# A change to a kernel

A Trainium2 kernel in Tile. Each change is traced through the code before it is run; then its result is given, and at the end why.

## The inputs

From the reference program:

~~~python
kernel_name = 'mk_sandwich_d1_jaxref_r2_b403cd'
_drawn_inputs = setup_inputs
def setup_inputs(seed: int=0):
    np.random.seed(seed)
    _w = jnp.asarray
    def _L0_attn_setup():
        import jax, jax.numpy as jnp
        import numpy as np
        H = 16
        W = 64
        NEG = -1000000000.0
        def _neighborhood(t, nb):
            tp = jnp.pad(t, ((0, 0), (W, W), (0, 0), (0, 0)))
            idx = jnp.arange(nb)[:, None] * W + jnp.arange(3 * W)[None, :]
            return tp[:, idx]
        key = jax.random.key(seed)
        k0, k1, k2 = jax.random.split(key, 3)
        B, N, C = (2, 2048, 512)
        x = jax.random.normal(k0, (B, N, C), dtype=jnp.float32)
        w_qkv = jax.random.normal(k1, (C, 3 * C), dtype=jnp.float32) * 0.02
        w_out = jax.random.normal(k2, (C, C), dtype=jnp.float32) * 0.02
        b_out = jnp.zeros((C,), dtype=jnp.float32)
        return {'x': x, 'w_qkv': w_qkv, 'w_out': w_out, 'b_out': b_out}
    _L0_attn_in = _L0_attn_setup()
    def _L0_ffn_setup():
        import jax, jax.numpy as jnp
        import numpy as np
        B, N, D = (4, 1024, 512)
        SPARSITY = 0.01
        key = jax.random.key(seed)
        k1, k2, k3 = jax.random.split(key, 3)
        x = jax.random.normal(k1, (B, N, D), dtype=jnp.float32)
        spatial = jax.random.normal(k2, (D, D), dtype=jnp.float32) * 0.02
        freq = jnp.fft.fft(spatial, axis=-1)
        k = int(D * SPARSITY)
        mag = jnp.abs(freq)
        kth = jax.lax.top_k(mag, k)[0][:, -1:]
        w_sparse = jnp.where(mag >= kth, freq, 0.0 + 0j)
        bias = jax.random.normal(k3, (D,), dtype=jnp.float32) * 0.01
        return {'x': x, 'w_freq_real': jnp.real(w_sparse).astype(jnp.float32), 'w_freq_imag': jnp.imag(w_sparse).astype(jnp.float32), 'bias': bias}
    _L0_ffn_in = _L0_ffn_setup()
    _d = {'L0_attn_x': _L0_attn_in['x'], 'L0_attn_w_qkv': _L0_attn_in['w_qkv'], 'L0_attn_w_out': _L0_attn_in['w_out'], 'L0_attn_b_out': _L0_attn_in['b_out'], 'L0_ffn_w_freq_real': _L0_ffn_in['w_freq_real'], 'L0_ffn_w_freq_imag': _L0_ffn_in['w_freq_imag'], 'L0_ffn_bias': _L0_ffn_in['bias']}
    _x0 = _d['L0_attn_x']
    _d['L0_attn_x'] = jax.random.normal(jax.random.fold_in(jax.random.key(seed), 1), (2, 8192, 512), dtype=_x0.dtype)
    del _x0
    return _d
def setup_inputs(seed=0):
    import zlib
    import numpy as np
    out = dict(_drawn_inputs(seed))
    spreads = {'L0_attn_b_out': (0.0, 0.1)}
    factors = {'L0_ffn_bias': 8.0}
    for name, (base, spread) in spreads.items():
        noise = np.random.default_rng([zlib.crc32(name.encode()), seed]).standard_normal(out[name].shape)
        drawn = base * np.exp(spread * noise) if base else spread * noise
        out[name] = jnp.asarray(drawn.astype(out[name].dtype))
    for name, factor in factors.items():
        out[name] = (out[name] * factor).astype(out[name].dtype)
    return out
~~~

## The kernel

This version passes the check below. Parts that the changes do not touch are left out, as marked.

~~~python
import math
from collections import defaultdict
from contextlib import ExitStack
import numpy as np
import concourse.bass as bass
import concourse.tile as tile
from concourse import mybir
from concourse.masks import make_identity
from concourse._compat import with_exitstack
F32 = mybir.dt.float32
F32R = mybir.dt.float32r
AF = mybir.ActivationFunctionType
ALU = mybir.AluOpType
AX = mybir.AxisListType
P = 128
H = 16
W = 64
HALF = W // 2
EPS = 1e-5
MASKED = -1e30
LOWEST = -3e38
TB = 512
NB = TB // P
WIN = P + W
# ... lines 25 to 41 left out
):
    nc = tc.nc
    B, N, C = x.shape
    DH = C // H
    KC = C // P
    R = P // DH
    NCHUNK = N // TB
    NG = N // W
    SCALE = DH**-0.5
    BACK = P - HALF
    HK = 2 * P + W
    KG = NG + HK
    KW = 2 * (NG + HK)
    const = ctx.enter_context(tc.tile_pool(name="const", bufs=1))
    dram = ctx.enter_context(tc.tile_pool(name="dram", bufs=1, space=bass.MemoryType.DRAM))
    ident = const.tile([P, P], F32, name="ident")
    make_identity(nc, ident)
    identr = const.tile([P, P], F32R, name="identr")
    nc.vector.tensor_copy(identr, ident)
    neghalf = const.tile([P, NB], F32, name="neghalf")
    nc.gpsimd.memset(neghalf, -0.5)
    qkd = [[dram.tile([R, 4, DH, N], F32, name=f"qkd_{b}_{c}") for c in range(KC)] for b in range(B)]
    kgd = [dram.tile([KC, R, 2, DH, NG], F32, name=f"kgd_{b}") for b in range(B)]
    vd = [dram.tile([N, C], F32, name=f"vd_{b}") for b in range(B)]
    td = [dram.tile([TB, C], F32, name=f"td_{k}") for k in range(B * NCHUNK)]
    wfd = dram.tile([2, C, C], F32, name="wfd")
    wod = dram.tile([2, C, C], F32, name="wod")
    def passes(ps, pairs, start=True, stop=True):
        terms = []
        for (wh, wl), (mh, ml) in pairs:
            terms += [(wh, mh), (wh, ml), (wl, mh)]
        for i, (w, m) in enumerate(terms):
            nc.tensor.matmul(ps, w, m, start=start and i == 0, stop=stop and i == len(terms) - 1)
    def mean_rstd(pool, mv, n, name):
        r = pool.tile([P, NB], F32, tag="rstd", name=f"rstd_{name}", bufs=6)
        nc.gpsimd.tensor_scalar_add(r[:, :n], mv[:, :, 1], EPS)
        nc.gpsimd.tensor_tensor(r[:, :n], r[:, :n], neghalf[:, :n], ALU.pow)
        return r
    def stats(pool, mv, src, name):
        bs = pool.tile([P, 6], F32, tag="bs", name=f"bs_{name}", bufs=4)
        nc.vector.bn_stats(bs, src)
        nc.vector.bn_aggr(mv, bs)
    order = [(b, n) for b in range(B) for n in range(NCHUNK)]
    NK = len(order)
    units = [(b, n, c) for b, n in order for c in range(KC)]
    NU = len(units)
# ... lines 88 to 91 left out
    ps_s = early_ps.enter_context(tc.tile_pool(name="ps_s", bufs=3, space=bass.MemoryType.PSUM))
    ks, qbufs = [], []
    fixed, QS, MX = {}, {}, {}
    def inside(u):
        return 0 <= u < NU
    def key_tile(pool, c):
        k = pool.tile([P, R, KW], F32R, name=f"ks_{c}")
        ks.append(k)
        if c < KC - 1:
            key_rows(c, 0, R)
    def key_rows(c, r, m):
        rows = ks[0][96:P, 0, :] if c else fixed["fold"][96:P, :]
        nc.vector.tensor_copy(ks[c][96:P, r : r + m], rows.unsqueeze(1).to_broadcast([P - 96, m, KW]))
    def query_tile(pool, i):
        q = pool.tile([P, R, TB], F32R, name=f"qs_{i}")
        nc.gpsimd.memset(q[96:P].bitcast(F32), 0.0)
        qbufs.append(q)
    def early_tiles(kp, c):
        if c < 0:
            mask = fixed["mask"] = kp.tile([P, 3, WIN], F32, name="mask")
            nc.sync.dma_start(out=mask, in_=masks.rearrange("v q k -> q v k"))
            fixed["fold"] = fixed["rows"].tile([P, KW], F32, name="fold_f", bufs=1)
            nc.sync.dma_start(out=fixed["fold"][96:P, :], in_=fold)
            return
        key_tile(kp, c)
        query_tile(kp, c)
    def load_unit(u, g):
# ... lines 119 to 121 left out
        qs = QS[u] = qbufs[u % len(qbufs)]
        lo, hi = n * TB - HALF, (n + 1) * TB + HALF
        if g == 0:
            if lo < 0:
                nc.gpsimd.memset(ks[c][0:96, :, NG : NG + HALF].bitcast(F32), 0.0)
            if hi > N:
                nc.gpsimd.memset(ks[c][0:96, :, KW - HALF : KW].bitcast(F32), 0.0)
        def heads(d, i, m):
            return d[:, i : i + m].rearrange("r i d t -> (i d) r t")
        def load(rows, i, m):
            rows = slice(rows, rows + m * DH)
            if i < 2:
                nc.sync.dma_start(out=qs[rows].bitcast(F32), in_=heads(qkd[b][c][:, :, :, n * TB : (n + 1) * TB], i, m))
                return
            for at, t0 in ((NG, lo), (KG + NG, hi - HK)):
                a, z = max(t0, 0), min(t0 + HK, N)
                nc.sync.dma_start(
                    out=ks[c][rows, :, at + a - t0 : at + z - t0].bitcast(F32),
                    in_=heads(qkd[b][c][:, :, :, a:z], i, m),
                )
                if n == 0:
                    nc.sync.dma_start(out=ks[c][rows, :, at - NG : at].bitcast(F32), in_=heads(kgd[b][c], i - 2, m))
        if g == 0:
            load(0, 0, 2)
        elif g == 1:
            load(DH, 2, 2)
        else:
            if u < 3:
                load(2 * DH, 0, 1)
            load(0, 2, 1)
    def repeat(u):
        qs = QS[u]
        nc.scalar.copy(qs[2 * DH : 3 * DH], qs[0:DH])
    pending = []
    def scores(u, i):
        b, n, c = units[u]
        j, r = divmod(i, R)
        if i == 0:
            MX[u] = fixed["wk"].tile([P, NB, 2, R], F32, tag="mx", name=f"mx_{u}", bufs=3)
        mx = MX[u]
        ps = ps_s.tile([P, NB, P], F32, tag="s", name=f"s_{u}_{i}").rearrange("p j q -> p (j q)")
        k, q = ks[c][0:96, r, :], QS[u][0:96, r, j * P : (j + 1) * P]
        at, w, g, l = ((0, P + WIN, 0, P), (KG - WIN, P + WIN, WIN, 0), (KG, P + WIN, 0, P), (KG - W, 2 * WIN, W, WIN))[j]
        if j == NB - 1:
            both = bass.AP(tensor=k.tensor, offset=k.offset + at, ap=[k.ap[0], [KW - WIN - at, 2], [1, WIN]])
            nc.tensor.matmul(ps[:, 0:w].rearrange("p (i w) -> p i w", i=2), q, both, start=True, stop=True)
        else:
            nc.tensor.matmul(ps[:, 0:w], q, k[:, at : at + w], start=True, stop=True)
        pending.append(lambda: score_maxima(u, i, mx, ps[:, g : g + NG], ps[:, l : l + WIN]))
    def score_maxima(u, i, mx, far, near):
        b, n, c = units[u]
        j, r = divmod(i, R)
        nc.vector.tensor_reduce(mx[:, j, 0, r : r + 1], far, AX.X, ALU.max)
        variant = 0 if n == 0 and j == 0 else 2 if n == NCHUNK - 1 and j == NB - 1 else 1
        junk = fixed["wk"].tile([P, WIN], F32, tag="junk", name=f"junk_{u}_{i}", bufs=1)
        nc.vector.tensor_tensor_reduce(
            junk, near, fixed["mask"][:, variant, :], 1.0, LOWEST, ALU.add, ALU.max, mx[:, j, 1, r : r + 1]
        )
    def negate(u):
        mx = MX.pop(u)
        mm = fixed["wk"].tile([P, NB, 2, 2 * R], F32R, tag="mm", name=f"mm_{u}")
        flat = mx.rearrange("p j g r -> p j (g r)")
        nc.scalar.mul(mm[:, :, 0], flat, -1.0)
        nc.gpsimd.tensor_tensor(mm[:, :, 1], flat, mm[:, :, 0], ALU.add)
        MX[u] = mm
    def maxima(u):
        mm = MX.pop(u)
        pool, tag = (ps_s, "s") if u == 0 else (fixed["ps_n"], "n")
        pm = pool.tile([P, NB, P], F32, tag=tag, name=f"pm_{u}")[0 : NB * 4 * R, 0]
        nc.tensor.matmul(pm, mm.rearrange("p j i k -> p (j i k)"), identr, start=True, stop=True)
        mr = fixed["rows"].tile([P, TB], F32R, tag="v", name=f"mr_{u}")[0 : NB * 4 * R, 0:P]
        nc.scalar.copy(mr, pm)
        MX[u] = mr
    def store_maxima(u):
        md = dram.tile([4 * R, TB], F32, tag="md", name=f"md_{u}", bufs=3)
        nc.sync.dma_start(out=md.rearrange("k (j q) -> j k q", q=P), in_=MX.pop(u).bitcast(F32))
        MX[u] = md
    def fold_maxima(u):
        nc.sync.dma_start(
            out=QS[u][96 : 96 + 4].bitcast(F32), in_=MX.pop(u).rearrange("(k r) t -> k r t", r=R)
        )
    with ExitStack() as cx:
        wp = cx.enter_context(tc.tile_pool(name="wp", bufs=1))
        ld = cx.enter_context(tc.tile_pool(name="ld", bufs=2))
        lt = cx.enter_context(tc.tile_pool(name="lt", bufs=2))
        ps_t = cx.enter_context(tc.tile_pool(name="ps_t", bufs=1, space=bass.MemoryType.PSUM))
        ps_m = cx.enter_context(tc.tile_pool(name="ps_m", bufs=4, space=bass.MemoryType.PSUM))
        wh = wp.tile([P, KC, 3 * C], F32R, name="wh")
        wl = wp.tile([P, KC, 3 * C], F32R, name="wl")
        xs, raw, spread, xT, kgs = {}, {}, {}, {}, {}
        def load_x(k):
            if k < NK:
                b, n = order[k]
                xs[k] = ld.tile([P, NB, C], F32, tag="x", name=f"x_{k}", bufs=1)
                nc.sync.dma_start(
                    out=xs[k], in_=x[b, n * TB : (n + 1) * TB, :].rearrange("(j p) c -> p j c", p=P)
                )
        def load_xt(k):
            if k < NK:
                b, n = order[k]
                raw[k] = ld.tile([P, KC, TB], F32, tag="xt", name=f"xt_{k}")
                nc.sync.dma_start(
                    out=raw[k], in_=xt[b, :, n * TB : (n + 1) * TB].rearrange("(k p) t -> p k t", p=P)
                )
        def moments(k):
            st = {}
            def measure(j):
                if j == 0:
                    st["mv"] = ld.tile([P, NB, 2], F32, tag="mv", name=f"mv_{k}")
                stats(ld, st["mv"][:, j], xs[k][:, j], f"x{k}_{j}")
            def finish():
                if k > 0:
                    load_x(k + 1)
                both = st["both"] = ld.tile([P, 2, NB], F32, tag="both", name=f"both_{k}")
                nc.gpsimd.tensor_copy(both[:, 0], st["mv"][:, :, 0])
                nc.gpsimd.tensor_scalar_add(both[:, 1], st["mv"][:, :, 1], EPS)
                nc.gpsimd.tensor_tensor(both[:, 1], both[:, 1], neghalf, ALU.pow)
            def turn():
                pt = ps_t.tile([P, P], F32, tag="t", name=f"pt_{k}")[0 : 2 * NB]
                nc.tensor.transpose(pt, st["both"].rearrange("p i j -> p (i j)"), ident)
                row = ld.tile([2 * NB, P], F32, tag="row", name=f"row_{k}", bufs=1)
                nc.scalar.copy(row, pt)
                rowd = st["rowd"] = dram.tile([2, TB], F32, tag="rowd", name=f"rowd_{k}", bufs=2)
                nc.sync.dma_start(out=rowd.rearrange("i (j t) -> (i j) t", t=P), in_=row)
            def fetch():
                spread[k] = ld.tile([P, 2, TB], F32, tag="spread", name=f"spread_{k}", bufs=1)
                nc.sync.dma_start(out=spread[k], in_=st["rowd"].partition_broadcast(P))
            return [lambda j=j: measure(j) for j in range(NB)] + [finish, turn, fetch]
        def normalize(k, kc):
            t, (mean, r) = raw[k][:, kc], (spread[k][:, i] for i in range(2))
            nc.vector.tensor_tensor(t, t, mean, ALU.subtract)
            nc.gpsimd.tensor_tensor(t, t, r, ALU.mult)
        def split_tokens(k, kc):
            if kc == 0:
                xT[k] = [lt.tile([P, KC, TB], F32R, tag=f"xT{i}", name=f"xT{i}_{k}") for i in range(2)]
            t = raw[k][:, kc]
            hi, lo = (a[:, kc] for a in xT[k])
            nc.scalar.copy(hi, t)
            nc.vector.tensor_tensor(lo, t, hi, ALU.subtract)
            if kc == KC - 1 and k > 0:
                load_xt(k + 2)
        second = moments(1)
        with tc.tile_pool(name="setup", bufs=1, side="right") as sp:
            HC = C // 2
            KH = HC // P
            def load(src, name):
                t = sp.tile(list(src.shape), F32, name=name)
                nc.sync.dma_start(out=t, in_=src)
                return t
            def halves(ap):
                return ap.rearrange("(t p) o -> p t o", p=P)
            def split(src, name):
                hi = sp.tile(list(src.shape), F32R, name=f"{name}_h")
                lo = sp.tile(list(src.shape), F32R, name=f"{name}_l")
                nc.scalar.copy(hi, src)
                nc.vector.tensor_tensor(lo, src, hi, ALU.subtract)
                return hi, lo
            spare = []
            def folded(which, ops):
                q = [load(halves(quads[which, i]), f"quad_{which}_{i}") for i in (0, 3, 1, 2)]
                first, s, d = ops
                nc.vector.tensor_tensor(q[0], q[0], q[1], first)
                nc.vector.tensor_tensor(q[2], q[2], q[3], first)
                nc.vector.tensor_tensor(q[1], q[s[0]], q[s[1]], s[2])
                nc.vector.tensor_tensor(q[3], q[d[0]], q[d[1]], d[2])
                spare.extend((q[0], q[2]))
                return q[1], q[3]
# ... lines 289 to 302 left out
            )
            def product(ps, terms, cols, start=True, stop=True):
                passes(
                    ps,
                    [
                        ((a[0][:, k, cols], a[1][:, k, cols]), (f[0][:, k], f[1][:, k]))
                        for a, f in terms
                        for k in range(KH)
                    ],
                    start,
                    stop,
                )
            pieces = {}
            def load_weights(i, c):
                cols = slice(i * C + c * P, i * C + (c + 1) * P)
                t = pieces[i, c] = sp.tile([P, KC, P], F32, tag="raw", name=f"w_{i}_{c}", bufs=6)
                nc.sync.dma_start(out=t, in_=w_qkv[:, cols].rearrange("(k p) o -> p k o", p=P))
            def split_weights(i, c):
                t = pieces[i, c]
                cols = slice(i * C + c * P, i * C + (c + 1) * P)
                nc.scalar.copy(wh[:, :, cols], t)
                nc.vector.tensor_tensor(wl[:, :, cols], t, wh[:, :, cols], ALU.subtract)
# ... lines 325 to 329 left out
            def weights(i):
                split_weights(*parts[i])
                if i + 6 < len(parts):
                    load_weights(*parts[i + 6])
# ... lines 334 to 352 left out
            sums = [sp.tile([P, KH, C], F32R, name=f"sum_{i}") for i in range(4)]
            def stage(i, c):
                pa = ps_m.tile([P, C], F32, tag="mm", name=f"pa_{c}_{i}")
                return pa, i, c
            def add(at, a, f, first):
                pa, _, c = at
                product(pa, [(a, f)], slice(c * P, (c + 1) * P), first, not first)
            def take(at):
                pa, i, c = at
                hi, lo = sums[2 * i][:, c], sums[2 * i + 1][:, c]
                nc.scalar.copy(hi, pa)
                nc.vector.tensor_tensor(lo, pa, hi, ALU.subtract)
                for step in todo.pop(0):
                    step()
# ... lines 367 to 373 left out
            for d in range(KC):
                cols = slice(d * P, (d + 1) * P)
                pm = ps_m.tile([P, C], F32, tag="mm", name=f"pm_{d}")
                product(pm, [(sums[0:2], cos), (sums[2:4], sin)], cols)
                if d % 3:
                    m = [t.rearrange("p k o -> p (k o)").bitcast(F32R) for t in spare[2 * d - 2 : 2 * d]]
                else:
                    m = [sp.tile([P, C], F32R, tag=f"wf{i}", name=f"wf{i}_{d}") for i in range(2)]
                nc.scalar.mul(m[0], pm, 1.0 / C)
                nc.vector.scalar_tensor_tensor(m[1], pm, 1.0 / C, m[0], ALU.mult, ALU.subtract)
                for i in range(2):
                    nc.sync.dma_start(out=wfd[i, d * P : (d + 1) * P, :], in_=m[i].bitcast(F32))
                for step in todo.pop(0):
                    step()
        kpe = early.enter_context(tc.tile_pool(name="kpe", bufs=1, side="right"))
        fixed["wk"] = early.enter_context(tc.tile_pool(name="wke", bufs=2, side="right"))
        wk = fixed["rows"] = cx.enter_context(tc.tile_pool(name="wk", bufs=2, side="right"))
        def project(k, c, st, is_k):
            b, n = order[k]
            hi, lo = xT[k]
            pp = ps_m.tile([P, TB], F32, tag="mm", name=f"pp_{k}_{c}_{is_k}")
            cols = slice(is_k * C + c * P, is_k * C + (c + 1) * P)
            passes(pp, [((wh[:, kc, cols], wl[:, kc, cols]), (hi[:, kc], lo[:, kc])) for kc in range(KC)])
            nc.scalar.copy(st[:, 2 * is_k], pp)
            nc.vector.tensor_tensor(st[:, 2 * is_k + 1], pp, st[:, 2 * is_k], ALU.subtract)
            if is_k:
                G = TB // W
                nc.gpsimd.tensor_copy(kgs[b][:, c, :, n * G : (n + 1) * G], st[:, 2:4, ::W])
                to = qkd[b][c][:, :, :, n * TB : (n + 1) * TB].rearrange("r i d t -> r d i t")
                for r in range(R):
                    nc.sync.dma_start(out=to[r], in_=st[r * DH : (r + 1) * DH].bitcast(F32))
                if n == NCHUNK - 1:
                    for r in range(R):
                        nc.sync.dma_start(
                            out=kgd[b][c, r].rearrange("i d g -> d i g"),
                            in_=kgs[b][r * DH : (r + 1) * DH, c].bitcast(F32),
                        )
        def values(k, j):
            b, n = order[k]
            hi, lo = xT[k]
            toks = slice(j * P, (j + 1) * P)
            pv = ps_m.tile([P, C], F32, tag="mm", name=f"pv_{k}_{j}")
            passes(
                pv,
                [((hi[:, kc, toks], lo[:, kc, toks]), (wh[:, kc, 2 * C :], wl[:, kc, 2 * C :])) for kc in range(KC)],
            )
            v = wk.tile([P, C], F32, tag="v", name=f"v_{k}_{j}")
            if j % 2:
                nc.vector.tensor_copy(v, pv)
            else:
                nc.scalar.copy(v, pv)
            nc.sync.dma_start(out=vd[b][n * TB + j * P : n * TB + (j + 1) * P, :], in_=v)
        outs = {}
        def load_out(c):
            t = outs[c] = wk.tile([P, C], F32, tag="v", name=f"wo_{c}")
            nc.sync.dma_start(out=t, in_=w_out[c * P : (c + 1) * P, :])
        def split_out(c):
            t = outs.pop(c)
            m = wk.tile([P, 4, TB], F32R, tag="qk", name=f"wos_{c}")
            nc.scalar.copy(m[:, 0], t)
            nc.vector.tensor_tensor(m[:, 1], t, m[:, 0], ALU.subtract)
            nc.sync.dma_start(
                out=wod[:, c * P : (c + 1) * P, :].rearrange("i p o -> p i o"), in_=m[:, 0:2].bitcast(F32)
            )
        def beside(k):
            parts = [[] for _ in range(12)]
            if k == 0:
                for i in range(2):
                    parts[3 + i].append(second[5 + i])
            if k + 2 < NK:
                m = moments(k + 2)
                for i, at in enumerate((4, 4, 5, 5, 5, 9, 10) if k == 0 else (0, 0, 1, 1, 2, 5, 10)):
                    parts[at].append(m[i])
            if k + 1 < NK:
                for kc in range(KC):
                    at = 5 + kc
                    parts[at].append(lambda kc=kc: normalize(k + 1, kc))
                    parts[at + 2].append(lambda kc=kc: split_tokens(k + 1, kc))
            if 1 <= k < 2 + KC - 1:
                parts[1].append(lambda: early_tiles(kpe, k - 2))
            if 8 <= k < 8 + KC:
                parts[3].append(lambda: load_out(k - 8))
                parts[9].append(lambda: split_out(k - 8))
            if 0 <= NK - 3 - k < 9:
                u, g = divmod(8 - (NK - 3 - k), 3)
                parts[6].append(lambda: load_unit(u, g))
            if k == NK - 1:
                first = [lambda u=u, i=i: (scores(u, i), pending.pop(0)()) for u in range(2) for i in range(R * NB)]
                for i, step in enumerate(first):
                    parts[1 + i // 3].append(step)
                parts[6].insert(1, lambda: negate(0))
                parts[8].insert(0, lambda: (maxima(0), store_maxima(0)))
                parts[10].insert(0, lambda: fold_maxima(0))
                parts[11].append(lambda: negate(1))
            return parts
        for k, (b, n) in enumerate(order):
            if n == 0:
                kgs[b] = wk.tile([P, KC, 2, NG], F32R, tag="kgs", name=f"kgs_{b}", bufs=1)
            parts = beside(k)
            def aside():
                for step in parts.pop(0):
                    step()
            for c in range(KC):
                st = wk.tile([P, 4, TB], F32R, tag="qk", name=f"qk_{k}_{c}")
                for i in range(2):
                    aside()
                    project(k, c, st, i)
            for j in range(NB):
                aside()
                values(k, j)
    keep = fixed["rows"] = late.enter_context(tc.tile_pool(name="keep", bufs=1))
    store_ps, store_sb = {}, {}
    def bias(pool, src, name):
        t = pool.tile([P, C], F32, name=name)
        nc.sync.dma_start(out=t, in_=src.partition_broadcast(P))
        return t
    def weights(pool, src, name):
        both = [pool.tile([P, KC, C], F32R, name=f"{name}_{i}") for i in range(2)]
        for i, t in enumerate(both):
            nc.sync.dma_start(out=t.bitcast(F32), in_=src[i].rearrange("(k p) c -> p k c", p=P))
        return both
    with ExitStack() as cx:
        kp = cx.enter_context(tc.tile_pool(name="kp", bufs=1))
        wk = cx.enter_context(tc.tile_pool(name="wk2", bufs=3))
        wv = cx.enter_context(tc.tile_pool(name="wv", bufs=2))
        ps_p = cx.enter_context(tc.tile_pool(name="ps_p", bufs=2, space=bass.MemoryType.PSUM))
        ps_n = fixed["ps_n"] = cx.enter_context(tc.tile_pool(name="ps_n", bufs=2, space=bass.MemoryType.PSUM))
        ps_d = cx.enter_context(tc.tile_pool(name="ps_d", bufs=1, space=bass.MemoryType.PSUM))
        PT, VT, NUM, DEN, VG, ATT, PO = {}, {}, {}, {}, {}, {}, {}
        key_tile(kp, KC - 1)
        query_tile(kp, KC - 1)
        ones = keep.tile([P, 2, DH], F32, name="ones")
        nc.gpsimd.memset(ones, 0.0)
        for j in range(2):
            nc.gpsimd.memset(ones[:, j, j : j + 1], 1.0)
        def load_near(b, n):
            vh = wv.tile([P, C], F32, tag="vh", name=f"vh_{b}_{n}")
            if n == 0:
                nc.gpsimd.memset(vh[0:BACK], 0.0)
                nc.sync.dma_start(out=vh[BACK:P], in_=vd[b][0:HALF, :])
            else:
                nc.sync.dma_start(out=vh, in_=vd[b][n * TB - BACK : n * TB + HALF, :])
            vt = wv.tile([P, NB, C], F32, tag="vt", name=f"vt_{b}_{n}")
            VT[b, n] = (vt, vh)
        def load_out(i, half):
            ks = slice(half * KC // 2, (half + 1) * KC // 2)
            nc.sync.dma_start(
                out=wo[i][:, ks].bitcast(F32), in_=wod[i].rearrange("(k p) c -> p k c", p=P)[:, ks]
            )
        def load_global(b):
            VG[b] = wv.tile([NG, C], F32, tag="vg", name=f"vg_{b}", bufs=2)
            nc.sync.dma_start(out=VG[b], in_=vd[b].rearrange("(g w) c -> g w c", w=W)[:, 0, :])
        def load_values(b, n, m, many=1):
            vt = VT[b, n][0]
            t0 = n * TB + HALF + m * P
            whole = min(many, (N - t0) // P)
            nc.sync.dma_start(
                out=vt[:, m : m + whole],
                in_=vd[b][t0 : t0 + whole * P, :].rearrange("(m p) c -> p m c", p=P),
            )
            if whole < many:
                nc.gpsimd.memset(vt[P - HALF :, m + whole], 0.0)
                nc.sync.dma_start(out=vt[0 : P - HALF, m + whole], in_=vd[b][t0 + whole * P :, :])
        class Softmax:
            def __init__(self, u):
                self.u = u
                self.b, self.n, self.c = units[u]
                self.g, self.l, self.d = ([None, None] for _ in range(3))
                PT[u] = self
            def exp(self, dst, src):
                nc.scalar.activation(dst, src, AF.Exp, scale=SCALE)
            def product(self, ps, r, lo, m, q0, w):
                nc.tensor.matmul(
                    ps, ks[self.c][:, r, lo : lo + m], QS[self.u][:, r, q0 : q0 + w], start=True, stop=True
                )
            def local(self, ps, r, m, q0, w):
                self.product(ps, r, (W, 3 * W, 5 * W, KG + 3 * W, KG + 5 * W)[m + 1], P, q0, w)
            def glob(self, r):
                pair, i = divmod(r, 2)
                if i == 0:
                    self.g[pair] = wk.tile([NG, 2, TB], F32, tag="ptg", name=f"ptg_{self.u}_{pair}")
                ps = ps_p.tile([P, TB], F32, tag="p", name=f"pg_{self.u}_{r}")
                self.product(ps[0:NG], r, KG, NG, 0, TB)
                self.exp(self.g[pair][:, i], ps[0:NG])
            def locals(self, pair):
                if self.l[pair] is None:
                    self.l[pair] = wk.tile([P, 2, 4 * WIN], F32, tag="ptl", name=f"ptl_{self.u}_{pair}", bufs=2)
                return self.l[pair]
            def first(self, r):
                pair, i = divmod(r, 2)
                l = self.locals(pair)[:, i]
                ps = ps_p.tile([P, TB], F32, tag="p", name=f"pa_{self.u}_{r}")
                self.local(ps[:, 0:WIN], r, 0, 0, WIN)
                self.local(ps[:, WIN : 2 * WIN], r, 1, P, WIN)
                self.local(ps[:, 2 * WIN :], r, 3, 3 * P, P)
                self.exp(l[:, W : W + 2 * WIN], ps[:, 0 : 2 * WIN])
                self.exp(l[:, W + 3 * WIN :], ps[:, 2 * WIN :])
            def second(self, pair):
                pl = self.locals(pair)
                ps = ps_p.tile([P, TB], F32, tag="p", name=f"pb_{self.u}_{pair}")
                for i in range(2):
                    self.local(ps[:, i * WIN : (i + 1) * WIN], 2 * pair + i, 2, 2 * P, WIN)
                for i in range(2):
                    self.local(ps[:, 2 * WIN + i * W : 2 * WIN + (i + 1) * W], 2 * pair + i, -1, 0, W)
                self.exp(
                    pl[:, :, W + 2 * WIN : W + 3 * WIN], ps[:, 0 : 2 * WIN].rearrange("p (i w) -> p i w", i=2)
                )
                self.exp(pl[:, :, 0:W], ps[:, 2 * WIN :].rearrange("p (i w) -> p i w", i=2))
            def select(self, pair, i, m):
                pl = self.l[pair][:, i : i + m].rearrange("p i w -> p (i w)")
                def keep(at, gap, n, w, step, base, more=0):
                    part = bass.AP(tensor=pl.tensor, offset=pl.offset + at, ap=[pl.ap[0], [gap, n], [1, w]])
                    nc.gpsimd.affine_select(
                        part, part, [[more, n], [step, w]], ALU.is_ge, 0.0, base=base, channel_multiplier=-step
                    )
                n = NB * m
                keep(W, WIN, n, P, 1, -1)
                keep(P, WIN, n - 1, P, -1, 0)
                keep(0, n * WIN - W, 2, W, -1, -W, W)
                if self.n == 0:
                    nc.gpsimd.memset(self.l[pair][0:BACK, i : i + m, 0:W], 0.0)
                if self.n == NCHUNK - 1:
                    nc.gpsimd.memset(self.l[pair][P - HALF :, i : i + m, W + 3 * WIN :], 0.0)
            def add(self, ps, fn, start):
                for r in range(R):
                    at, lhsT, rhs = fn(r)
                    nc.tensor.matmul(ps[r * DH : (r + 1) * DH, at], lhsT, rhs, start=start, stop=True, skip_group_check=True)
            def head(self, r):
                return slice((self.c * R + r) * DH, (self.c * R + r + 1) * DH)
            def num_g(self):
                NUM[self.u] = keep.tile([P, 2, TB], F32, tag="num", name=f"num_{self.u}", bufs=2)
                ps = ps_n.tile([P, TB], F32, tag="n", name=f"ng_{self.u}")
                vg = VG[self.b]
                self.add(ps, lambda r: (slice(0, TB), vg[:, self.head(r)], self.g[r // 2][:, r % 2]), True)
                nc.scalar.copy(NUM[self.u][:, 0], ps)
            def den_g(self):
                DEN[self.u] = ps_d.tile([P, TB], F32, tag="d", name=f"den_{self.u}")
                self.add(
                    DEN[self.u], lambda r: (slice(0, TB), ones[0:NG, 0], self.g[r // 2][:, r % 2]), True
                )
            def num_l(self, m):
                if m < 0:
                    self.nl = ps_n.tile([P, TB], F32, tag="n", name=f"nl_{self.u}")
                vt, vh = VT[self.b, self.n]
                v = vh if m < 0 else vt[:, m]
                at, src = max(m, 0) * P, W + m * WIN
                w = W if m < 0 else P if m == NB - 1 else WIN
                src = 0 if m < 0 else src
                self.add(
                    self.nl,
                    lambda r: (slice(at, at + w), v[:, self.head(r)], self.l[r // 2][:, r % 2, src : src + w]),
                    m < 0,
                )
                if m == NB - 1:
                    nc.scalar.copy(NUM[self.u][:, 1], self.nl)
            def gather(self, pair):
                l = self.l[pair]
                d = self.d[pair] = wk.tile([P, 2, NB, W], F32, tag="ptd", name=f"ptd_{self.u}_{pair}", bufs=2)
                def part(at):
                    return bass.AP(tensor=l.tensor, offset=l.offset + at, ap=[l.ap[0], [WIN, 2 * NB], [1, W]])
                nc.gpsimd.tensor_tensor(d.rearrange("p i m w -> p (i m) w"), part(0), part(W), ALU.add)
            def den_l(self, half):
                ps = DEN[self.u].rearrange("p (m w) -> p m w", w=P)
                for r in range(R):
                    if half:
                        l = self.l[r // 2][:, r % 2]
                        rhs = bass.AP(tensor=l.tensor, offset=l.offset + 2 * W, ap=[l.ap[0], [WIN, NB], [1, W]])
                    else:
                        rhs = self.d[r // 2][:, r % 2]
                    nc.tensor.matmul(
                        ps[r * DH : (r + 1) * DH, :, half * W : (half + 1) * W],
                        ones[:, 1],
                        rhs,
                        start=False,
                        stop=True,
                        skip_group_check=True,
                    )
        class Finish:
            def __init__(self, u):
                self.u = u
            def turn(self):
                self.dt = keep.tile([P, TB // DH, DH], F32, tag="dt", name=f"dt_{self.u}", bufs=1)
                nc.vector.transpose(self.dt.rearrange("p b w -> p (b w)"), DEN.pop(self.u))
            def invert(self):
                self.rc = keep.tile([P, 2, TB // DH], F32, tag="rc", name=f"rc_{self.u}", bufs=2)
                nc.vector.reciprocal(self.rc.rearrange("p g b -> p b g"), self.dt[:, :, 0:2])
            def spread(self, g):
                if g == 0:
                    self.rb = keep.tile([P, 2, TB], F32, tag="rb", name=f"rb_{self.u}", bufs=1)
                nc.vector.transpose(self.rb[:, g], self.rc[:, g].unsqueeze(2).to_broadcast([P, TB // DH, DH]))
            def combine(self, g):
                num = NUM[self.u]
                eng = nc.gpsimd if self.u < NU - 2 else nc.vector
                if g < 2:
                    eng.tensor_tensor(num[:, g], num[:, g], self.rb[:, g], ALU.mult)
                else:
                    k, c = divmod(self.u, KC)
                    if c == 0:
                        ATT[k] = keep.tile([P, KC, TB], F32, tag="att", name=f"att_{k}", bufs=2)
                    eng.tensor_tensor(ATT[k][:, c], num[:, 0], num[:, 1], ALU.add)
        class Project:
            def __init__(self, i):
                self.i, self.k, self.j = i, *divmod(i, NB)
                self.toks = slice(self.j * P, (self.j + 1) * P)
            def high(self):
                self.pool, self.bufs, *self.tags = store_sb.get("pool", (keep, 1, "ath", "atl"))
                self.hi = self.pool.tile([P, KC, P], F32R, tag=self.tags[0], name=f"ath_{self.i}", bufs=self.bufs)
                nc.scalar.copy(self.hi, ATT[self.k][:, :, self.toks])
            def low(self):
                self.lo = self.pool.tile([P, KC, P], F32R, tag=self.tags[1], name=f"atl_{self.i}", bufs=self.bufs)
                nc.vector.tensor_tensor(self.lo, ATT[self.k][:, :, self.toks], self.hi, ALU.subtract)
            def part(self, i):
                c, which = divmod(i, 3)
                if i == 0:
                    pool, tag = store_ps.get("pool", (ps_n, "n"))
                    self.po = pool.tile([P, C], F32, tag=tag, name=f"po_{self.i}")
                a, w = (self.hi, self.hi, self.lo)[which], wo[which == 1]
                nc.tensor.matmul(self.po, a[:, c], w[:, c], start=i == 0, stop=i == 3 * KC - 1)
            def bias(self):
                pool, bufs, *_ = store_sb.get("pool", (keep, 2))
                bufs = 4 if store_sb else bufs
                self.t = pool.tile([P, C], F32, tag="po", name=f"t_{self.i}", bufs=bufs)
                total = keep.tile([P, 1], F32, tag="total", name=f"total_{self.i}", bufs=2)
                nc.vector.tensor_tensor_reduce(self.t, self.po, bo[0], 1.0, 0.0, ALU.add, ALU.add, total)
                nc.vector.tensor_scalar_mul(mvs[:, self.i, 0:1], total, -1.0 / C)
            def measure(self):
                far = keep.tile([P, C], F32, tag="far", name=f"fart_{self.i}", bufs=1)
                nc.scalar.activation(
                    far, self.t, AF.Square, bias=mvs[:, self.i, 0:1], accum_out=mvs[:, self.i, 1:2]
                )
            def store(self):
                nc.sync.dma_start(out=td[self.k][self.j * P : (self.j + 1) * P, :], in_=self.t)
        PLAN = """
            L0 L1 L2 hs ng dg oe M t0 M om t1 M ne n- n0 n1 n2 n3 dl de c0 ls c1 c2 ot S b0 M S
            o a0 M S o a1 M mx k0 p0 S o dT b1 M sm S o S a2 M M dI S o a3 M k1 p1 S o S g0 M M
            S o g1 M S o g2 M S o g3 M S o M fm vi va bo qc S o M S o S
        """
        plan = PLAN.replace("L0", "vg L0").replace("L2", "L2 v0").split()
        NOW = "t0 t1 c0 c1 c2".split()
        TAIL = NOW + "hs ls h+ l+ oe om ot".split() + ["o"] * 3 * KC + ["hz", "lz"]
        wo, bo = [], []
        mvs = keep.tile([P, NU, 2], F32, name="mvs")
        FIN = {}
        def slot(s):
            ops = {f"L{g}": lambda g=g: load_unit(s + 3, g) for g in range(3)}
            ops["M"] = lambda: pending and pending.pop(0)()
            if inside(s + 3):
                ops["qc"] = lambda: repeat(s + 3)
            if inside(s + 2):
                it = iter(range(R * NB))
                ops["S"] = lambda: scores(s + 2, next(it))
            if inside(s + 1):
                if s > 0:
                    ops["ne"] = lambda: negate(s + 1)
                ops |= {"mx": lambda: maxima(s + 1), "sm": lambda: store_maxima(s + 1), "fm": lambda: fold_maxima(s + 1)}
            if s % KC == KC - 2 and inside(s + 2) and units[s + 2][1] == 0:
                ops["vg"] = lambda b=units[s + 2][0]: load_global(b)
            if inside(s + KC) and s // KC + 1 < NK:
# ... lines 732 to 743 left out
            if s == 1:
                wo.extend(keep.tile([P, KC, C], F32R, name=f"wo_{i}") for i in range(2))
                ops["bo"] = lambda: bo.append(bias(keep, b_out, "bo"))
            if s in (1, 2, 4, 5):
                ops["vi"] = lambda i=(1, 2, 4, 5).index(s): load_out(*divmod(i, 2))
            if inside(s):
                e = Softmax(s)
                for r in range(R):
                    ops[f"g{r}"] = lambda r=r: e.glob(r)
                    ops[f"a{r}"] = lambda r=r: e.first(r)
                for pair in range(R // 2):
                    ops[f"b{pair}"] = lambda pair=pair: e.second(pair)
                    ops[f"p{pair}"] = lambda pair=pair: e.gather(pair)
                ops |= {"k0": lambda: e.select(0, 0, 2), "k2": lambda: e.select(1, 0, 1), "k3": lambda: e.select(1, 1, 1), "k1": lambda: e.select(1, 0, 2)}
            if inside(s - 1):
# ... lines 759 to 777 left out
            if s > NU and inside(s - LAG + 1):
                y = PO[s - LAG + 1] = Project(s - LAG + 1)
                ops |= dict(zip(("hz", "lz") if s == NU + 1 else ("h+", "l+"), (y.high, y.low)))
            if inside(s - LAG - 1):
                z = PO.pop(s - LAG - 1)
                ops |= {"oe": z.bias, "om": z.measure, "ot": z.store}
            return ops
        NX, NT = 6, 3
        pools, xring, tring = {}, [], []
        def tokens(a):
            return a.rearrange("(j p) c -> p j c", p=P)
        def load_x3(k):
            if k < NK:
                b, n = order[k]
                nc.sync.dma_start(out=xring[k % NX], in_=tokens(x[b, n * TB : (n + 1) * TB, :]))
        def load_t3(k):
            if k < NK:
                nc.sync.dma_start(out=tring[k % NT], in_=tokens(td[k]))
        class Group:
            def __init__(self, k, j0, j1):
                self.k, self.j0, self.j1 = k, j0, j1
                self.n, self.name = j1 - j0, f"{k}_{j0}"
                self.blocks = [Block(self, j) for j in range(j0, j1)]
            def small(self, what, m=1):
                t = pools["first"].tile([P, NB, m], F32, tag=what, name=f"{what}_{self.name}", bufs=12)
                return t[:, 0 : self.n]
            def rstd(self, what, var, n=1):
                r = self.small(what)
                nc.gpsimd.tensor_scalar(r, var, 1.0 / n, EPS, ALU.mult, ALU.add)
                nc.gpsimd.tensor_tensor(r, r, neghalf[:, 0 : self.n].unsqueeze(2), ALU.pow)
                return r
            def moved(self, what, mv, r):
                m = self.small(what)
                nc.gpsimd.tensor_tensor(m, mv[:, :, 0:1], r, ALU.mult)
                return m
            def prepare(self):
                at = self.k * NB
                mv = mvs[:, at + self.j0 : at + self.j1]
                self.r1 = self.rstd("r1", mv[:, :, 1:2], C)
                self.m1 = self.moved("m1", mv, self.r1)
            def after_residual(self):
                self.r2 = self.rstd("r2", self.mv2[:, :, 1:2])
                self.m2 = self.moved("m2", self.mv2, self.r2)
                nc.gpsimd.tensor_scalar_mul(self.m2, self.m2, -1.0)
            def after_last(self):
                self.less = self.small("less")
                nc.gpsimd.tensor_scalar_mul(self.less, self.total, -1.0 / C)
            def after_spread(self):
                r = self.r3 = self.small("r3")
                nc.gpsimd.tensor_scalar(r, self.squares, 1.0 / C, EPS, ALU.mult, ALU.add)
                nc.gpsimd.tensor_tensor(r, r, neghalf[:, 0 : self.n].unsqueeze(2), ALU.pow)
                s = self.s3 = self.small("s3")
                nc.gpsimd.tensor_tensor(s, self.less, r, ALU.mult)
                nc.gpsimd.tensor_tensor(s, s, self.m1, ALU.add)
        class Block:
            def __init__(self, group, j):
                self.g, self.k, self.j = group, group.k, j
                self.i, self.name = j - group.j0, f"{group.k}_{j}"
            def stats(self, what, src):
                g = self.g
                if self.i == 0:
                    setattr(g, what, g.small(what, 2))
                stats(pools["first"], getattr(g, what)[:, self.i], src, f"{what}{self.name}")
            def end(self, what):
                if self.i == self.g.n - 1:
                    getattr(self.g, f"after_{what}")()
            def prepare(self):
                if self.i == 0:
                    self.g.prepare()
            def residual(self):
                self.x1 = xring[self.k % NX][:, self.j]
                self.t = tring[self.k % NT][:, self.j]
                nc.vector.scalar_tensor_tensor(self.x1, self.t, self.g.r1[:, self.i], self.x1, ALU.mult, ALU.add)
                self.stats("mv2", self.x1)
                if self.j == NB - 1:
                    load_t3(self.k + NT)
                self.end("residual")
            def normalize(self):
                self.xn = pools["first"].tile([P, C], F32, tag="xn", name=f"xn3_{self.name}", bufs=2)
                nc.scalar.activation(
                    self.xn, self.x1, AF.Identity, bias=self.g.m2[:, self.i], scale=self.g.r2[:, self.i]
                )
            def transpose(self):
                pt = self.pt = pools["t"].tile([P, KC, P], F32, tag="t", name=f"pt3_{self.name}")
                for kc in range(KC):
                    nc.tensor.transpose(pt[:, kc, :], self.xn[:, kc * P : (kc + 1) * P], ident)
            def halves(self):
                hi = pools["wk"].tile([P, KC, P], F32R, tag="xh", name=f"xh_{self.name}", bufs=3)
                lo = pools["wk"].tile([P, KC, P], F32R, tag="xl", name=f"xl_{self.name}", bufs=3)
                nc.scalar.copy(hi, self.pt)
                nc.vector.tensor_tensor(lo, self.pt, hi, ALU.subtract)
                self.xT = (hi, lo)
            def ffn(self):
                hi, lo = self.xT
                self.pf = pools["f"].tile([P, C], F32, tag="f", name=f"pf_{self.name}")
                passes(self.pf, [((hi[:, c], lo[:, c]), (wf[0][:, c], wf[1][:, c])) for c in range(KC)])
            def last(self):
                g = self.g
                if self.i == 0:
                    g.total = g.small("total")
                self.t2 = pools["wk"].tile([P, C], F32, tag="t2", name=f"t2_{self.name}", bufs=13)
                nc.vector.tensor_tensor_reduce(
                    self.t2, self.pf, bf, 1.0, 0.0, ALU.add, ALU.add, g.total[:, self.i]
                )
                self.end("last")
            def spread(self):
                g = self.g
                if self.i == 0:
                    g.squares = g.small("squares")
                far = keep.tile([P, C], F32, tag="far", name=f"far_{self.name}", bufs=1)
                nc.scalar.activation(
                    far, self.t2, AF.Square, bias=g.less[:, self.i], accum_out=g.squares[:, self.i]
                )
                self.end("spread")
            def finish(self):
# ... lines 893 to 895 left out
                if left in LAST:
                    nc.vector.tensor_scalar(
                        self.t2, self.t2, g.r3[:, self.i], g.s3[:, self.i], ALU.mult, ALU.add
                    )
                else:
                    nc.scalar.activation(
                        self.t2, self.t2, AF.Identity, bias=g.s3[:, self.i], scale=g.r3[:, self.i]
                    )
                eng = nc.vector if left <= 10 else nc.gpsimd
                eng.tensor_tensor(self.t2, self.t2, self.x1, ALU.add)
                t0 = n * TB + self.j * P
# ... lines 907 to 909 left out
        LAST = range(2, 9, 2)
# ... lines 911 to 913 left out
        STEPS = "prepare residual normalize transpose halves ffn last spread finish".split()
        GAPS = dict(zip(STEPS, (0, 2, 2, 1, 1, 1, 1, 1, 2)))
        BATCHED = ("normalize", "spread", "finish")
        when, before = {}, [0] * len(blocks)
        for step in STEPS:
            for i, blk in enumerate(blocks):
                at = i if step == "prepare" else before[i] + GAPS[step]
                if step in BATCHED:
                    at = max(at, max(before[blocks.index(o)] for o in blk.g.blocks) + GAPS[step])
# ... lines 923 to 928 left out
        PLACES = "prepare ffn halves last finish normalize spread residual transpose".split()
# ... lines 930 to 932 left out
        def advance(at):
            for _, i, step in sorted(todo[at]):
                getattr(blocks[i], step)()
        LAG = KC + 2
        SOON = 5
        rest = []
        for s in range(NU + LAG + 1):
            if s == NU - 1:
                early.close()
                kp3 = late.enter_context(tc.tile_pool(name="kp3", bufs=1, side="right"))
                xring += [kp3.tile([P, NB, C], F32, name=f"x3r_{i}") for i in range(2)]
                tring += [kp3.tile([P, NB, C], F32, name=f"t3r_{i}") for i in range(1)]
                pools["first"] = late.enter_context(tc.tile_pool(name="first3", bufs=1, side="right"))
# ... lines 946 to 950 left out
            ops = slot(s)
            for op in plan if s <= NU else TAIL:
                if op in ops:
                    rest.append(ops[op]) if s > NU and op not in NOW else ops[op]()
            if s == NU:
                advance(0), advance(1)
# ... lines 957 to 962 left out
    with ExitStack() as cx:
        ld = cx.enter_context(tc.tile_pool(name="ld3", bufs=1))
        pools["wk"] = cx.enter_context(tc.tile_pool(name="wk3", bufs=2))
        ps_o = cx.enter_context(tc.tile_pool(name="ps_o", bufs=2, space=bass.MemoryType.PSUM))
        pools["t"] = cx.enter_context(tc.tile_pool(name="ps_t3", bufs=2, space=bass.MemoryType.PSUM))
        pools["f"] = cx.enter_context(tc.tile_pool(name="ps_f", bufs=3, space=bass.MemoryType.PSUM))
        store_ps["pool"] = (ps_o, "o")
        store_sb["pool"] = (pools["wk"], 3, "xh", "xl")
        xring += [ld.tile([P, NB, C], F32, name=f"x3r_{i}") for i in range(2, NX)]
        tring += [ld.tile([P, NB, C], F32, name=f"t3r_{i}") for i in range(1, NT)]
# ... lines 973 to 981 left out
_INS = [
# ... lines 983 to 988 left out
def _folds(re, im):
    n = re.shape[0]
    h = n // 2
    to = slice(n - 1, h, -1)
    quads = np.zeros((2, 4, h, h), re.dtype)
    rows = np.zeros((4, h), re.dtype)
    cols = np.zeros((h, 4), re.dtype)
    for i, w in enumerate((re, im)):
# ... lines 997 to 999 left out
        quads[i, 3, 1:, 1:] = w[to, to]
        rows[2 * i] = w[h, :h]
        rows[2 * i + 1, 1:] = w[h, to]
        cols[:, 2 * i] = w[:h, h]
        cols[1:, 2 * i + 1] = w[to, h]
    rows[2, 0] = 0
    rows[3, 0] = re[h, h]
    return quads, rows, cols
def _dft(n):
    turn = np.outer(np.arange(n // 2 + 1), np.arange(n)) % n * (2.0 * math.pi / n)
    cos, sin = np.cos(turn), np.sin(turn)
    sin[0] = cos[-1]
    return np.stack([cos[:-1], sin[:-1]]).astype(np.float32)
def _masks():
    q = np.arange(P)[:, None]
    k = np.arange(WIN)[None, :]
    inside = (k >= q) & (k < q + W)
    seen = np.stack([inside & (k >= HALF), inside, inside & (k < P + HALF)])
    return np.where(seen, 0.0, MASKED).astype(np.float32)
def _fold(ng):
    f = np.zeros((P - 96, 2, ng + 2 * P + W), np.float32)
    f[0:4:2, :, :ng] = 1.0
    f[1:4:2, :, ng:] = 1.0
    f[2:4] *= -1.0
    return f.reshape(P - 96, -1)
def kernel(**inputs):
# ... lines 1026 to 1029 left out
    _, N, C = given["L0_attn_x"].shape
    given["xt"] = np.ascontiguousarray(given["L0_attn_x"].transpose(0, 2, 1))
    folds = _folds(np.asarray(inputs["L0_ffn_w_freq_real"]), np.asarray(inputs["L0_ffn_w_freq_imag"]))
    given |= dict(zip(("quads", "rows", "cols"), folds))
    given |= {"dft": _dft(C), "masks": _masks(), "fold": _fold(N // W)}
    arrays, args = {}, []
    for name, a in given.items():
        arrays[f"in_{name}_dram"] = a
        args.append(
            nc.dram_tensor(f"in_{name}_dram", a.shape, mybir.dt.from_np(a.dtype), kind="ExternalInput").ap()
        )
    shape = given["L0_attn_x"].shape
    args.append(nc.dram_tensor("out_0_dram", shape, F32, kind="ExternalOutput").ap())
# ... lines 1043 to 1047 left out
~~~

## The check

Each version is built for the chip and then run in the instruction-level simulator with its race detector on. The run must end, and the outputs must be finite and agree with the reference within bounds. A version can fail by a data race, a semaphore race, a deadlock, NaN or inf, wrong values, a read of memory that it has not written, or a refusal by the build. The simulator fills memory that was never written with NaN and refuses most reads of bytes that still belong to an earlier tile. Tile gives a tile its slot at its first write; tiles of one tag take their slots in the order in which the code first writes them, while other ready work may be reordered; a deadlock over slots is found when the kernel is built.

## Change 1, to the kernel above

~~~diff
--- before.py
+++ after.py
@@ -508,11 +508,12 @@
             nc.gpsimd.memset(ones[:, j, j : j + 1], 1.0)
         def load_near(b, n):
             vh = wv.tile([P, C], F32, tag="vh", name=f"vh_{b}_{n}")
-            if n == 0:
-                nc.gpsimd.memset(vh[0:BACK], 0.0)
-                nc.sync.dma_start(out=vh[BACK:P], in_=vd[b][0:HALF, :])
-            else:
-                nc.sync.dma_start(out=vh, in_=vd[b][n * TB - BACK : n * TB + HALF, :])
+            for rows in range(0, P, W):
+                if n == 0:
+                    nc.gpsimd.memset(vh[rows : rows + HALF], 0.0)
+                    nc.sync.dma_start(out=vh[rows + HALF : rows + W], in_=vd[b][0:HALF, :])
+                else:
+                    nc.sync.dma_start(out=vh[rows : rows + W], in_=vd[b][n * TB - HALF : n * TB + HALF, :])
             vt = wv.tile([P, NB, C], F32, tag="vt", name=f"vt_{b}_{n}")
             VT[b, n] = (vt, vh)
         def load_out(i, half):
@@ -573,12 +574,13 @@
                 ps = ps_p.tile([P, TB], F32, tag="p", name=f"pb_{self.u}_{pair}")
                 for i in range(2):
                     self.local(ps[:, i * WIN : (i + 1) * WIN], 2 * pair + i, 2, 2 * P, WIN)
-                for i in range(2):
-                    self.local(ps[:, 2 * WIN + i * W : 2 * WIN + (i + 1) * W], 2 * pair + i, -1, 0, W)
+                self.product(ps[0:W, 2 * WIN : 2 * WIN + W], 2 * pair, 2 * W, W, 0, W)
+                self.local(ps[:, 2 * WIN + W :], 2 * pair + 1, -1, 0, W)
                 self.exp(
                     pl[:, :, W + 2 * WIN : W + 3 * WIN], ps[:, 0 : 2 * WIN].rearrange("p (i w) -> p i w", i=2)
                 )
-                self.exp(pl[:, :, 0:W], ps[:, 2 * WIN :].rearrange("p (i w) -> p i w", i=2))
+                self.exp(pl[0:W, 0, 0:W], ps[0:W, 2 * WIN : 2 * WIN + W])
+                self.exp(pl[:, 1, 0:W], ps[:, 2 * WIN + W :])
             def select(self, pair, i, m):
                 pl = self.l[pair][:, i : i + m].rearrange("p i w -> p (i w)")
                 def keep(at, gap, n, w, step, base, more=0):
@@ -589,9 +591,11 @@
                 n = NB * m
                 keep(W, WIN, n, P, 1, -1)
                 keep(P, WIN, n - 1, P, -1, 0)
-                keep(0, n * WIN - W, 2, W, -1, -W, W)
+                nc.gpsimd.memset(self.l[pair][W:P, 0, 0:W], 0.0)
+                keep(0, n * WIN - W, 2, W, -1, 0)
                 if self.n == 0:
-                    nc.gpsimd.memset(self.l[pair][0:BACK, i : i + m, 0:W], 0.0)
+                    nc.gpsimd.memset(self.l[pair][0:HALF, 0, 0:W], 0.0)
+                    nc.gpsimd.memset(self.l[pair][0:BACK, 1, 0:W], 0.0)
                 if self.n == NCHUNK - 1:
                     nc.gpsimd.memset(self.l[pair][P - HALF :, i : i + m, W + 3 * WIN :], 0.0)
             def add(self, ps, fn, start):
~~~

### Trace

**Step 1. The hunks.**
- `load_near`: `vh` (tag "vh", [128, 512]) now holds one 64-token block twice, at rows 0:64 and 64:128, in place of 128 consecutive tokens.
- `second`: for i=0 the m=-1 product becomes a 64-key matmul into `ps[0:W, 384:448]`; i=1 keeps 128 keys into `ps[:, 448:512]`. The single exp becomes two.
- `select`: a new memset of `l[pair][64:128, 0, 0:64]`; the third `keep` gets base 0 and more 0; the n==0 memset becomes two.

**Step 2. Key columns.** NG=128, HK=320, KG=448. `load` puts token `lo = n*TB-32` at column NG=128. The old m=-1 product starts at column W=64 and takes 128 columns.
- Rows 0:64 are columns 64:128, the global keys.
- Rows 64:128 are columns 128:192, tokens n*TB-32 .. n*TB+31.
- Old `vh` row p is token n*TB-96+p, so row 64 is n*TB-32. The two agree.
- `_masks` has `k >= q` and `k < q+W`, with k=0 at token lo. In this block query q (0..63) keeps local key k' when k' >= q.

New i=0: `product(..., 2*pair, 2*W, W, 0, W)` reads columns 128:192, so local key k' sits on row k'. For i=1 key k' stays on row 64+k', and rows 0:64 are still exp of global-key scores.

**Step 3. Fold rows for i=1, rows 0:64.** `_fold` sets `f[0:4:2, :, :ng]`, so columns below 128 use the global maximum. The exp is at most about 1, and the rows are finite but must be zeroed.

**Step 4. New `vh`.** For n>0 rows 0:64 and 64:128 both hold tokens n*TB-32 .. n*TB+31. This matches i=0 on rows 0:64 and i=1 on rows 64:128.
- For n=0 the memsets cover 0:32 and 64:96, and the DMAs cover 32:64 and 96:128 with tokens 0..31. All 128 rows are written.
- For n=15 the range 7648..7712 lies inside N=8192.
- Each memset spans 32 partitions and starts at 0 or 64.

Every byte that `num_l(-1)` reads has a writer.

**Step 5. PSUM in `second`.** All four matmuls have start=True in one bank. The Trainium skill, page "PSUM — Partial Sum Buffer", states that such a matmul clears bits and not data, and none of the four accumulates. `ps[64:128, 384:448]` is now never written. The new exps read `ps[0:W, 384:448]` and `ps[:, 448:512]`, both written, so the hole is not read. The 64-column output starts at partition 0 and both operands span 128 partitions, so all four matmuls share one row tile.

**Step 6. Is `l[64:128, 0, 0:64]` read before it is written?** No exp writes it now. Its readers are tested in `select(pair, 0, 2)`: n=8, and `pl` is 1536 wide.
- `keep(64, 192, 8, 128, 1, -1)` covers 64+192t .. 192+192t: 64:192, ..., 832:960 (t=4), ..., 1408:1536. Columns 0:64 are untouched.
- `keep(128, 192, 7, 128, -1, 0)` covers 128:256, ..., 704:832 (t=3), ..., 1280:1408. Columns 0:64 are untouched again.
- The memset then writes rows 64:128 of columns 0:64, before the third `keep` in code order. Tile records that write-then-read dependency.

The PLAN string has `k0` and `k1`, both with m=2, and each follows its `b0` or `b1`. `k2` and `k3` are not among its words. Lines 759 to 777 of `slot` are left out. The hole is filled before any read.

**Step 7. Who masks columns 768:832 (i=1, m=-1)?** The predicate is `base + channel_multiplier*p + more*t + step*x >= 0`, otherwise fill 0. Step 2 confirms it: the old third `keep` at t=0 gives -64 + p - x >= 0, that is k' >= q.

The second `keep` has step -1, base 0, multiplier +1, so it keeps p >= x. At t=3 it covers 704:832. For x in 0..63 this is the last block of i=0 (columns 704:768). For x in 64..127 it is columns 768:832, with x = 64+q, so p >= 64+q. That zeroes rows 0:64 and keeps k' >= q on rows 64:128. This line is unchanged, so columns 768:832 need nothing from the third `keep`, and the suspicion from step 3 ends here.

**Step 8. The new third `keep`.** `keep(0, 1472, 2, 64, -1, 0)`, with more=0.
- t=0, columns 0:64: p - x >= 0. Rows 0:64 keep k' >= q, as step 2 requires. Rows 64:128 pass the test and keep the memset's zeros.
- t=1, columns 1472:1536: the old value was -64 + 64 + p - x, the new one is 0 + 0 + p - x. They are identical.

**Step 9. The n==0 memsets.** Tokens -32..-1 are zero keys whose exp must be dropped.
- i=0: they sit on rows 0:32, and `[0:HALF, 0, 0:W]` clears them.
- i=1: they sit on rows 64:96, and `[0:BACK, 1, 0:W]` clears 0:96, the range the old line cleared for both heads.
- Real tokens 0..31 remain on rows 32:64 (i=0) and 96:128 (i=1), where `vh` holds them.

A zero-key score minus a negative local maximum is scaled by 32^-0.5 before the exp. With weights of 0.02 and C=512 the scores are a few units at most, so no inf arises before the clearing.

**Step 10. Numerator.** `num_l(-1)` multiplies `vh[:, head(r)]` by `l[:, r%2, 0:64]` over 128 rows.
- Even r: rows 0:64 are weighted correctly, and rows 64:128 give 0 times finite values.
- Odd r: rows 0:64 give 0 times finite values, and rows 64:128 are weighted correctly.

Each token counts once despite the duplicate.

**Step 11. Denominator.** `gather` adds `part(0)` and `part(W)` elementwise, and `den_l` sums all 128 rows with `ones[:, 1]`. For t=0 the sum is over columns 0:64 plus 64:128. A sum over all rows does not depend on which row carries a weight. `part(0)` reads rows 64:128 of columns 0:64, the zeros from step 6, and `p0`/`p1` follow `k0`/`k1` in PLAN. The totals are unchanged.

**Step 12. Ordering, slots, space.**
- No tile, tag, `bufs` or shape changes, so no space sum is needed.
- The first write of "ptl" is still an exp in `first`. The first write of `vh` is still in `load_near`.
- The two DMAs into `vh` write disjoint rows and both read `vd[b]`; Tile generates their waits.
- The new GpSimd memset writes SBUF only. Its neighbours are `affine_select`s: the Trainium skill, page "GPSIMD Engine Reference", warns of reads of partitions another core wrote, and here Tile generates the waits between them.
- The memset may not overtake earlier readers of the slot, since it belongs to the tile that `first` already opened.
- No block with waits is removed.

**Step 13. Weighing.** No fault was found. The riskiest new access is the third `keep` reading `l[64:128, 0, 0:64]`, which no exp writes; `nc.gpsimd.memset(self.l[pair][W:P, 0, 0:W], 0.0)` just before it closes this. The next risk, the unmasked global rows of i=1, is closed by `keep(P, WIN, n - 1, P, -1, 0)`. The forecast is a pass.

Verdict before the run: it passes the check (chance of passing: 88 in 100).

### Result

The version passed the check.

## Why change 1 passed

A near version read memory that it had not written, or went out of bounds:

~~~text
RuntimeError: Attempt to read data for sbuf tensor ptl_0_0_8894 (id: 758) accessed memory that's potentially conflicting with
  - xT0_30_8111 (line 256, id: 688)
~~~

From that version to this one:

~~~diff
--- before.py
+++ after.py
@@ -592,6 +592,6 @@
                 keep(W, WIN, n, P, 1, -1)
                 keep(P, WIN, n - 1, P, -1, 0)
+                nc.gpsimd.memset(self.l[pair][W:P, 0, 0:W], 0.0)
                 keep(0, n * WIN - W, 2, W, -1, 0)
-                nc.gpsimd.memset(self.l[pair][W:P, 0, 0:W], 0.0)
                 if self.n == 0:
                     nc.gpsimd.memset(self.l[pair][0:HALF, 0, 0:W], 0.0)
~~~

The change leaves a hole: for the even head, `self.exp(pl[0:W, 0, 0:W], ...)` fills rows 0:64 only, so no exp writes `l[pair][64:128, 0, 0:64]`. The third `keep`, `keep(0, n * WIN - W, 2, W, -1, 0)`, is an in-place `affine_select(part, part, ...)` over all 128 partitions; its first block is columns 0:64, so it reads the hole. The first two `keep` calls start at columns 64 and 128 and miss it.

The guard is `nc.gpsimd.memset(self.l[pair][W:P, 0, 0:W], 0.0)` standing before that `keep`. Rows 64:128 pass `p - x >= 0`, so the zeros survive into `gather` and `num_l(-1)`.

The near version put the memset after the `keep`. Its run stopped on a read of `ptl_0_0` (unit 0, pair 0, the first `select`) in bytes still belonging to `xT0_30`, a tile of the closed pool `lt`. The message names no instruction; the third `keep` is likely the reader, being the line the memset changed places with. The rule is the checker's, seen in the message: a tile's bytes must be written under its name before most reads of them. In the original kernel one full-height exp wrote those rows. On a chip the later memset would likely overwrite the stale values (not run); the pass settles nothing about the chip.

The trace in hindsight. The forecast was right. Step 6 decided it, finding the unwritten rows 64:128 of columns 0:64 and the memset ahead of the third `keep`; the near run failed at that swap. Step 7 closed the odd head: block t=3 of the second `keep` spans 704:832. Step 12 is false on one point: PLAN runs `b0` before `a0` and `b1` before `a2`, so the first write of "ptl" is an exp in `second`, not in `first`; that exp, the one on `pl[:, :, W + 2 * WIN : W + 3 * WIN]`, is unchanged, so the slot is still opened by the same write and the conclusion holds. Step 6 relied on left-out lines of `slot` not rebinding `k0`/`k1`. Step 9's "a few units at most" was an estimate, and step 5's acceptance of the 64-column matmul by the build was assumed; the pass shows that none of the three did harm in the build and in the simulator on these inputs, though it does not measure the scores.

To carry over. When a change shrinks the partition range that a producer writes into a tile, list every full-height reader of the dropped rows, in-place selects included, and confirm that the fill stands before the first of them in code order.
